# A change to a kernel

A Trainium2 kernel in Tile. Each change is traced through the code before it is run; then its result is given, and at the end why.

## The inputs

From the reference program:

~~~python
kernel_name = 'mk_pixart_seq_d1_seqx_r4_5fe24f'
~~~

The reference program's inputs, by name, type and shape:

~~~text
x: float32 [16, 256, 256]
cond_1024: float32 [16, 256]
ctx_1024: float32 [16, 256, 256]
L0_xcond_W_mod: float32 [256, 1536]
L0_xcond_b_mod: float32 [1536]
L0_xcond_W_qkv: float32 [256, 768]
L0_xcond_b_qkv: float32 [768]
L0_xcond_W_proj: float32 [256, 256]
L0_xcond_b_proj: float32 [256]
L0_xcond_W_qc: float32 [256, 256]
L0_xcond_b_qc: float32 [256]
L0_xcond_W_kvc: float32 [256, 512]
L0_xcond_b_kvc: float32 [512]
L0_xcond_W_cproj: float32 [256, 256]
L0_xcond_b_cproj: float32 [256]
L0_xcond_W_mlp1: float32 [256, 1024]
L0_xcond_b_mlp1: float32 [1024]
L0_xcond_W_mlp2: float32 [1024, 256]
L0_xcond_b_mlp2: float32 [256]
~~~

## The kernel

This version passes the check below. Parts that the changes do not touch are left out, as marked.

~~~python
from collections import defaultdict
from itertools import islice, zip_longest
from contextlib import ExitStack
import concourse.bass as bass
import concourse.tile as tile
from concourse import mybir
from concourse.masks import make_identity
from concourse._compat import with_exitstack
F32 = mybir.dt.float32
F32R = mybir.dt.float32r
AF = mybir.ActivationFunctionType
ALU = mybir.AluOpType
AX = mybir.AxisListType
P = 128
EPS = 1e-6
@with_exitstack
def pixart_block(
    ctx: ExitStack,
    tc: tile.TileContext,
    x, cond, ctxt,
    W_mod, b_mod, W_qkv, W_proj, b_proj, W_qc, W_kvc,
    W_cproj, b_cproj, W_mlp1, W_mlp2, b_mlp2, bias_rows,
    out,
):
    nc = tc.nc
    B, N, H = x.shape
    NH = 16
    HD = H // NH
    SCALE = HD ** -0.5
    NT = N // P
    KC = H // P
    MLP = W_mlp1.shape[1]
    NF = MLP // P
    class InOrder:
        def __init__(self, eng, on):
            self.eng, self.on = eng, on
        def __getattr__(self, op):
            f = getattr(self.eng, op)
            def issue(*a, **k):
                i = f(*a, **k)
                return tc.keep_in_program_order(i) if self.on else i
            return issue
    E_ = {'M': ((-46, -37, -26, -24, -20, -20, -18), (-24, -17, -10, -8, 1, 1, 1), (-3, 1, 4, 7, 9, 9, 9), (8, 11, 13, 15)), 'LN': {'s': 'pool', 'c': 'pool', 'q': 'pool'}, 'ON': (1, 1, 1), 'H': (7, 11, 14, 15), 'AP': 23, 'DV': (1, 2), 'E': (-14, -6, -2, 2), 'HP': (1, 0, 2), 'W1P': [(-9, 2), (-8, 2), (-7, 2), (-6, 2), (-4, 5), (-4, 7), (-3, 1), (-3, 5)], 'W2P': [(-4, 4), (-4, 7), (-3, 2), (-3, 4), (-3, 6), (-3, 7), (-2, 0), (-2, 2), (-2, 4), (-2, 6), (-1, 0)], 'PRE': 'z0qp z0kp load ld2 ld3 rest L0a L0b silu b9 brow turn b2 L0f scale hik lok T0t shift b1 T0h T0l hiq one0a loq hiv bk K0a K0m L1a L1n lov L2a L2b bq K0h K0x K0y L1e K0l K0s Q0a Q0m Q0h Q0x0 Q0y0a T1t Q0l Q0s0 Q0r ldm T1h V0a V0b z1qa T1l bv L2c z1kp L3a L3b L3p L3c K1a K1b', 'SL': {(-1, 0): 'Q1a Q1b K1x K1y K1l K1s', (-1, 1): 'T2t T2h T2p V1a Q1x Q1y Q1l Q1s', (-1, 2): 'V1b rest', (-1, 3): 'rest z2ka', (-1, 4): 'M0 rest one1 ld4', (-1, 5): 'K2a vone', (-1, 6): 'K2m z2qa', (-1, 7): 'cpm2 c1 one2', (0, 0): 'cpm0 rest', (0, 1): 'rest', (0, 4): 'rest', (1, 0): 'rest', (1, 2): 'rest', (1, 4): 'rest'}}
    PE = InOrder(nc.tensor, True)
    ACT, DVE, POOL, SP = (InOrder(e, True) for e in (nc.scalar, nc.vector, nc.gpsimd, nc.sync))
    const = ctx.enter_context(tc.tile_pool(name="const", bufs=1))
    work = ctx.enter_context(tc.tile_pool(name="work", bufs=2))
    dram = ctx.enter_context(tc.tile_pool(name="dram", bufs=2, space=bass.MemoryType.DRAM))
    psum = ctx.enter_context(tc.tile_pool(name="psum", bufs=2, space=bass.MemoryType.PSUM))
    LONG, SHORT = "gen", "tr"
    def ps_gen(name, tag=SHORT):
        return psum.tile([P, 512], F32, tag=tag, name=name, bufs=1 if tag == LONG else 3)
    zw = work.tile([P, 2, 256], F32, tag="R", name="zw", bufs=1)[:, 0]
    DVE.memset(zw, 0.0)
    wz = const.tile([P, P], F32, name="wz")
    DVE.memset(wz, 0.0)
    ident = const.tile([P, P], F32, name="ident")
    make_identity(nc, ident)
    mxs = const.tile([P, 4, 80], F32, name="mxs")
    POOL.memset(mxs, 0.0)
    mxs = [mxs[:, i] for i in range(4)]
    mhalf = const.tile([P, 2], F32, name="mhalf")
    POOL.memset(mhalf, -0.5)
    def gap(pool, n, name):
        pool.tile([P, n // 4], F32, tag=name, name=name, bufs=1)
    APART = 16
    big, qks = [], []
    for i in range(3):
        if i == 2:
            gap(const, 64, "gap_w2")
        t = const.tile([P, 16 * N + APART], F32R, name=f"big{i}")
        big.append(t[:, :16 * N].rearrange("p (s a n) -> p s a n", s=2, n=N))
        qks.append([t[:, c:c + 8 * N].rearrange("p (a n) -> p a n", n=N) for c in (0, 8 * N + APART)])
    vts = [const.tile([P, NT, NH, 32], F32, name=f"v{i}") for i in range(3)]
    wt = const.tile([P, 16 * H + 2 * APART], F32R, name="wself")
    wself = wt[:, :16 * H].rearrange("p (a h) -> p a h", h=H)
    wtok = wt[:, 8 * H + 2 * APART:].rearrange("p (a h) -> p a h", h=H)
    cb = const.tile([P, H], F32, name="cb")
    ones = cb[:8]
    DVE.memset(ones, 1.0)
    sw = work.tile([P, 2, 256], F32, tag="y", name="sw", bufs=1)
# ... lines 82 to 85 left out
    ct_ = work.tile([B, 2, H], F32, tag="qkh", name="c_sb", bufs=3)
# ... lines 87 to 89 left out
    X = {}
    def tok(ap, b):
        return ap[b].rearrange("(t p) h -> p t h", p=P)
    def load_x(b):
        X[b] = work.tile([P, NT, H], F32, tag="x", name=f"x_{b}", bufs=6)
        SP.dma_start(X[b], tok(x, b))
    brow = const.tile([32, P], F32, name="brow")
    def stage(w_ap, c0, name, tag="pt", bufs=5, t=None, q=SP):
        if t is None:
            t = work.tile([P, KC, H], F32, tag=tag, name=name, bufs=bufs)
        q.dma_start(t, w_ap[:, c0:c0 + H].rearrange("(k p) c -> p k c", p=P))
        return t
    def apart(w):
        return w.rearrange("p k (q c) -> p k c q", c=KC)
    def chunks_of(w):
        return w.rearrange("p k (c q) -> p k c q", c=KC)
    def split(hi, lo, src, eng=POOL, hp=0):
        (DVE, POOL, ACT)[E_['HP'][hp]].tensor_copy(hi, src) if E_['HP'][hp] < 2 else ACT.copy(hi, src)
        eng.tensor_tensor(lo, src, hi, ALU.subtract)
    def stage_rows(t, w_ap):
        for i in range(4):
            r = i % 2 * P + i // 2 * 64
            SP.dma_start(t[32 * i:32 * i + 32], w_ap[r:r + 64].rearrange("(g q) c -> q g c", q=32))
    def wtile(name, c):
        return [const.tile([P, KC, c], F32R, name=f"{name}{s}") for s in ("h", "l")]
# ... lines 115 to 118 left out
    cpT = const.tile([P, 12, B], F32, name="cpT")
    bqkv = const.tile([P, 6, B], F32, name="bqkv")
    sc1 = const.tile([P, 2, 2, B], F32, name="sc1")
    bT = const.tile([P, 32], F32, name="bT")
    bP = const.tile([P, 2, 2, KC], F32, name="bP")
    sT = const.tile([P, KC, B], F32, name="sT")
    gd = dram.tile([B, 4, H], F32, name="gd", bufs=1)
    cd = dram.tile([1, H], F32, name="cd", bufs=1)
    st = psum.tile([P, 2, 512], F32, tag="st", name="st", bufs=1)
    sp = psum.tile([P, 2, 512], F32, tag="s", name="s", bufs=1)
    spots = []
    def cols(dst, src, rhs, bias, name, stack=False, more=0.0):
        pst = st[:, len(spots) % 2, 2 * B * len(spots):]
        spots.append(name)
        n = 0
        for w in src:
            for t in range(w.shape[2] // P):
                for k in range(KC):
                    PE.matmul(pst[:, n * B:n * B + P], w[:, k, t::2] if stack else w[:, k, t * P:(t + 1) * P], rhs[:, k],
                              start=(k == 0), stop=(k == KC - 1))
                n += 1
        DVE.scalar_tensor_tensor(dst, pst[:, :n * B].rearrange("p (n b) -> p n b", b=B), more,
                                 bias.unsqueeze(2).to_broadcast([P, n, B]), ALU.add, ALU.add)
    def busy(n, where):
        for _ in range(n):
            PE.matmul(where[:, :P], zw[:, :P], zw[:, :P], start=True, stop=True)
    ts = [work.tile([P, 2, KC, H], F32, tag="pt", name=f"wf{i}", bufs=5) for i in range(3)]
    wm0, wm1, wk, wq, wv = (ts[i // 2][:, i % 2] for i in range(5))
    dummy = const.tile([P, 2], F32, name="dummy")
    def f_load():
        X[0] = work.tile([P, NT, H], F32, tag="x", name="x_0", bufs=6)
        ACT.dma_start(X[0], tok(x, 0))
        for i, r in enumerate((BQKV, BQC)):
            ACT.dma_start(bP[:, i], bias_rows[r:r + 4].rearrange("(s r) (q c) -> (r q) s c", r=2, c=KC))
        stage(W_mod, H, "", t=wm1)
        SP.dma_start(brow, bias_rows)
        stage(W_qkv, H, "", t=wk)
        stage(W_mod, 0, "", t=wm0)
        stage(W_qkv, 0, "", t=wq)
        load_x(1)
        stage(W_qkv, 2 * H, "", t=wv)
    def f_silu():
        ACT.activation(dummy, mhalf, AF.Tanh)
        ACT.activation(th, c_sb, AF.Tanh, scale=0.5)
        DVE.scalar_tensor_tensor(th, th, 1.0, c_sb, ALU.add, ALU.mult)
    def f_turn():
        pst = st[:, 1, 480:]
        for k in range(KC):
            PE.transpose(pst[:, k * B:(k + 1) * B], th[:, k * P:(k + 1) * P], ident[:B, :B])
        for dst in (sw[:, :, :B], sT):
            ACT.mul(dst, pst[:, :KC * B].rearrange("p (k b) -> p k b", k=KC), 0.5)
    def f_brow():
        pst = sp[:, 1, :32]
        PE.transpose(pst[:, :32], brow, ident[:32, :32])
        ACT.copy(bT, pst[:, :32])
    def f_scale():
        cols(sc1[:, 0], [wm1], sw, bT[:, BMOD + 2:BMOD + 4], "scale", more=1.0)
    def f_shift():
        cols(shT[:, :, :B], [wm0], sw, bT[:, BMOD:BMOD + 2], "shift")
    def f_b(i):
        w = (wq, wk, wv)[i]
        cols(bqkv[:, 2 * i:2 * i + 2], [w], shT, bP[:, 0, i] if i < 2 else bT[:, BQKV + 4:BQKV + 6],
             "b" + "qkv"[i], i < 2)
    def f_hi(i):
        src, dst = (wq, wk, wv)[i], (Wq, Wk, Wv)[i][0]
        if i < 2:
            src, dst = apart(src), chunks_of(dst)
        ACT.copy(dst, src)
    def f_lo(i):
        w = (Wq, Wk, Wv)[i]
        if i < 2:
            POOL.tensor_tensor(chunks_of(w[1]), apart((wq, wk)[i]), chunks_of(w[0]), ALU.subtract)
        else:
            POOL.tensor_tensor(w[1], wv, w[0], ALU.subtract)
    def f_mod_load():
        for k, w in ((0, wm0), (2, wm1)):
            stage(W_mod, (3 + k // 2) * H, "", t=w)
    def f_mod(k):
        pst = ps_gen(f"cpm{k}", SHORT)
        for n in range(KC):
            for i in range(KC):
                PE.matmul(pst[:, n * B:(n + 1) * B], (wm0, wm1)[k // 2][:, i, n * P:(n + 1) * P], sT[:, i],
                          start=(i == 0), stop=(i == KC - 1))
        DVE.tensor_tensor(cpT[:, 6 + k:8 + k], pst[:, :KC * B].rearrange("p (n b) -> p n b", b=B),
                          bT[:, BMOD + 6 + k:BMOD + 8 + k].unsqueeze(2).to_broadcast([P, KC, B]), ALU.add)
        if k:
            DVE.tensor_scalar(sc1[:, 1], cpT[:, 8:10], 1.0, None, ALU.add)
    def setup_rest():
        gb = work.tile([B, 2, 2, H], F32, tag="pt", name="gb", bufs=5)
        gA, bb = gb[:, 0], gb[:, 1]
        cs = work.tile([1, 2, H], F32, tag="xg", name="cs")
# ... lines 210 to 219 left out
        ACT.copy(gA[:, 0], pst[:B, :H])
        POOL.tensor_tensor(gA[:, 0], gA[:, 0], bb[:, 0], ALU.add)
        yield
        pst = ps_gen("ps_pb")
        for k in range(KC):
            PE.matmul(pst[:B, :H], bqkv[:, 4 + k], wp[:, k], start=(k == 0), stop=(k == KC - 1))
        ACT.copy(gA[:, 1], pst[:B, :H])
        POOL.tensor_tensor(gA[:, 1], gA[:, 1], bb[:, 1], ALU.add)
        POOL.tensor_tensor(gA[:, 1], gA[:, 1], gA[:, 0], ALU.mult)
        SP.dma_start(gd[:, 0:2], gA)
# ... lines 230 to 235 left out
        ACT.copy(cs, pst[:1, :H])
        POOL.tensor_tensor(bc, cs, bc, ALU.add)
        SP.dma_start(cd, bc)
        yield
# ... lines 240 to 254 left out
    def layernorm(src, name):
        o = Box()
        def stats():
            o.st = work.tile([P, NT, 6], F32, tag="bnst", bufs=4, name=f"st_{name}")
            for t in range(NT):
                DVE.bn_stats(o.st[:, t], src()[:, t])
        def rstd(power=True):
            o.mv = work.tile([P, NT, 2], F32, tag="bnmv", bufs=4, name=f"mv_{name}")
            for t in range(NT):
                DVE.bn_aggr(o.mv[:, t], o.st[:, t])
            o.rs = work.tile([P, NT], F32, tag="rstd", bufs=4, name=f"rs_{name}")
            if power:
                o.pow()
        def pow():
            POOL.tensor_scalar(o.rs, o.mv[:, :, 1], EPS, None, ALU.add)
            POOL.tensor_tensor(o.rs, o.rs, mhalf, ALU.pow)
        def apply(eng=E_['LN'].get(name[0])):
            o.xn = work.tile([P, NT, H], F32, tag="xn", name=f"xn_{name}", bufs=3)
            for t in range(NT):
                if eng == "act":
                    ACT.activation(o.xn[:, t], src()[:, t], AF.Identity, bias=o.nb[:, t:t + 1],
                                   scale=o.rs[:, t:t + 1])
                else:
                    (DVE if eng == "dve" else POOL).tensor_scalar(
                        o.xn[:, t], src()[:, t], o.mv[:, t, 0:1], o.rs[:, t:t + 1],
                        ALU.subtract, ALU.mult)
        def apply_half(t, eng=POOL):
            if t == 0:
                o.xn = work.tile([P, NT, H], F32, tag="xn", name=f"xn_{name}", bufs=3)
                eng.tensor_scalar(o.xn[:, t], src()[:, t], o.mv[:, t, 0:1], o.rs[:, t:t + 1],
                                   ALU.subtract, ALU.mult)
            else:
                ACT.activation(o.xn[:, t], src()[:, t], AF.Identity, bias=o.nb[:, t:t + 1],
                               scale=o.rs[:, t:t + 1])
        def rstd_bias():
            rstd(False)
            o.nb = work.tile([P, NT], F32, tag="rstd", name=f"nb_{name}", bufs=4)
            DVE.tensor_scalar(o.nb, o.mv[:, :, 0], -1.0, None, ALU.mult)
            pow()
            POOL.tensor_tensor(o.nb, o.nb, o.rs, ALU.mult)
        o.rstd_bias = rstd_bias
        def apply_bias():
            o.nb = work.tile([P, NT], F32, tag="rstd", name=f"nb_{name}", bufs=4)
            DVE.scalar_tensor_tensor(o.nb, o.mv[:, :, 0], -1.0, o.rs, ALU.mult, ALU.mult)
        o.apply_half, o.apply_bias = apply_half, apply_bias
        def stat(t):
            if t == 0:
                o.st = work.tile([P, NT, 6], F32, tag="bnst", bufs=4, name=f"st_{name}")
            DVE.bn_stats(o.st[:, t], src()[:, t])
        o.steps, o.pow, o.stat = [stats, rstd, apply], pow, stat
        return o
    def transposed(src, name, scale=None, pool=False):
        o = Box()
        def place():
            o.ps = ps_gen(f"psT_{name}", SHORT)
        def turn(fs=range(KC)):
            if len(fs) == KC:
                place()
            for f in fs:
                for t in range(NT):
                    PE.transpose(o.ps[:, f * N + t * P:f * N + (t + 1) * P],
                                 src()[:, t, f * P:(f + 1) * P], ident)
        def half(h, behind=None):
            rows = slice(64 * h, 64 * h + 64)
            for f in range(KC):
                for t in range(NT):
                    c = f * N + t * P + 64 * h
                    i = PE.transpose(o.ps[:, c:c + 64], src()[rows, t, f * P:(f + 1) * P], ident[rows, rows])
                    if behind is not None:
                        tc.add_manual_dep(i.ins, behind.ins.name, mybir.DependencyInfo(
                            mybir.DependencyClass.Sync, mybir.DependencyReason.DATA), reason="lanes of one bank")
                        behind = None
                    yield i
        o.half = half
        def high():
            hi = work.tile([P, KC, N], F32R, tag="xTh", name=f"xTh_{name}", bufs=4)
            lo = work.tile([P, KC, N], F32R, tag="xTl", name=f"xTl_{name}", bufs=4)
            o.xT = (hi, lo)
            if scale is None:
                ACT.copy(hi.rearrange("p k n -> p (k n)"), o.ps)
            else:
                for f in range(KC):
                    ACT.activation(hi[:, f], o.ps[:, f * N:(f + 1) * N], AF.Identity, scale=scale[f])
        def low():
            hi, lo = o.xT
            if scale is None:
                DVE.tensor_tensor(lo.rearrange("p k n -> p (k n)"), o.ps,
                                  hi.rearrange("p k n -> p (k n)"), ALU.subtract)
            else:
                for f in range(KC):
                    DVE.scalar_tensor_tensor(lo[:, f], o.ps[:, f * N:(f + 1) * N], scale[f],
                                             hi[:, f], ALU.mult, ALU.subtract)
        def full():
            o.y = work.tile([P, KC, N], F32, tag="y", name=f"y_{name}", bufs=1)
            if scale is None:
                ACT.copy(o.y.rearrange("p k n -> p (k n)"), o.ps)
            else:
                for f in range(KC):
                    ACT.activation(o.y[:, f], o.ps[:, f * N:(f + 1) * N], AF.Identity, scale=scale[f])
        def rest_pool():
            hi, lo = o.xT
            POOL.tensor_tensor(lo, o.y, hi, ALU.subtract)
        def low_pool():
            full()
            rest_pool()
        o.full, o.rest_pool, o.place = full, rest_pool, place
        o.parts = [turn, high, low]
        o.low_pool = low_pool
        o.turn, o.high, o.low = turn, high, low_pool if pool else low
        return o
    def mm3(dst, W, f, xT):
        n = 0
        for k in range(KC):
            for a, b in ((W[0], xT[0]), (W[0], xT[1]), (W[1], xT[0])):
                PE.matmul(dst, a[:, k, f * P:(f + 1) * P], b[:, k],
                          start=(n == 0), stop=(n == 3 * KC - 1))
                n += 1
    def mm3_tok(dst, xT, t, W, kn=KC, start=True, stop=True):
        n = 0
        for k in range(kn):
            for a, b in ((xT[0], W[0]), (xT[0], W[1]), (xT[1], W[0])):
                PE.matmul(dst, a[:, k, t * P:(t + 1) * P], b[:, k],
                          start=(start and n == 0), stop=(stop and n == 3 * kn - 1))
                n += 1
    def lane(o, half):
        rows = slice(half * 64, half * 64 + 64)
        for low in (False, True):
            for f in range(2):
                for k in range(KC):
                    for a, b in (((1, 0),) if low else ((0, 0), (0, 1))):
                        xT, W = o.src.xT, o.W
                        x_, w_ = xT[a][rows, k], W[b][rows, k]
                        if o.tok:
                            x_ = x_[:, f * P:(f + 1) * P]
                        else:
                            w_ = w_[:, f * P:(f + 1) * P]
                        i = PE.matmul(o.ps[:, f * N:(f + 1) * N], *((x_, w_) if o.tok else (w_, x_)),
                                      start=o.fresh, stop=(half == 1 and low and k == KC - 1),
                                      skip_group_check=True)
                        if half and o.behind:
                            tc.add_manual_dep(i.ins, o.behind.ins.name, mybir.DependencyInfo(
                                mybir.DependencyClass.Sync, mybir.DependencyReason.DATA), reason="lanes of one bank")
                            o.behind = None
                        o.fresh = False
                        yield
    def begin_of(x):
        x.ps, x.fresh, x.behind = ps_gen(f"ps_{x.name}", LONG if x.tok else SHORT), True, None
    def side_by_side(x, y):
        return [lane(o, half) if o else iter(()) for half, o in enumerate((x, y))]
    def lanes(x, y):
        if x:
            begin_of(x)
        return zip_longest(*side_by_side(x, y))
    def uneven(pair, n0=12, n1=12):
        run(zip_longest(*(islice(p, n) for p, n in zip(pair, (n0, n1)))))
    def run(steps, n=12):
        for _ in islice(steps, n):
            pass
    def to_stack(W, src, bias, dst, which, name):
        o = Box()
        lo_row = (2, 1)[which]
        o.W, o.src, o.tok, o.name = W, src, False, name
        def first():
            o.ps = ps_gen(f"ps_{name}", SHORT)
            mm3(o.ps[:, 0:N], W, 0, src.xT)
        def third():
            mm3(o.ps[:, N:], W, 1, src.xT)
        def second():
            third()
            high()
        def high():
            o.hi = work.tile([P, KC, N], F32R, tag="qkh", name=f"h_{name}", bufs=3)
            for f in range(KC):
                i = ACT.activation(o.hi[:, f], o.ps[:, f * N:(f + 1) * N], AF.Identity, bias=bias[f])
                if f == 0:
                    o.copied = i
        def low():
            if name == "k0":
                gap(work, 64, "gap_l")
            o.lo = work.tile([P, KC, N], F32R, tag="qkl", name=f"l_{name}", bufs=3)
            if name == "k0":
                gap(work, 192 + 128, "gap_mx")
            for f in range(KC):
                DVE.scalar_tensor_tensor(o.lo[:, f], o.ps[:, f * N:(f + 1) * N], bias[f], o.hi[:, f],
                                         ALU.add, ALU.subtract)
        def low_pool():
            o.lo = work.tile([P, KC, N], F32R, tag="qkl", name=f"l_{name}", bufs=3)
            y = work.tile([P, KC, N], F32, tag="y", name=f"y_{name}", bufs=1)
            for f in range(KC):
                ACT.activation(y[:, f], o.ps[:, f * N:(f + 1) * N], AF.Identity, bias=bias[f])
            POOL.tensor_tensor(o.lo, y, o.hi, ALU.subtract)
        def send(part, q=SP):
            row = (0, 3 - lo_row, lo_row)[part]
            q.dma_start(dst[row:row + 4 * 31 + 1:4].bitcast(F32), (o.hi if part < 2 else o.lo).bitcast(F32))
        def send_some(part, gs, q=SP):
            row, src = (0, 3 - lo_row, lo_row)[part], o.hi if part < 2 else o.lo
            for g in gs:
                q.dma_start(dst[row:row + 4 * 31 + 1:4, 2 * g:2 * g + 2].bitcast(F32),
                            src[g:g + 4 * 31 + 1:4].bitcast(F32))
        o.send, o.send_some = send, send_some
        o.parts = [first, second, low]
        o.third = third
        o.low_pool = low_pool
        o.high, o.low = high, low
        o.send_high = lambda: [send(part) for part in range(2)]
        o.send_low = lambda: send(2)
        o.steps = [first, second]
        return o
    def to_v(W, src, vt, name):
        o = Box()
        o.W, o.src, o.tok, o.name = W, src, True, f"v_{name}"
        def first():
            o.ps = ps_gen(f"psv_{name}", LONG)
            mm3_tok(o.ps[:, 0:H], src.xT, 0, W)
        def second():
            mm3_tok(o.ps[:, H:], src.xT, 1, W)
            keep()
        def keep():
            ACT.copy(vt[:, :, :, 0:2 * HD:2], o.ps.rearrange("p (t h i) -> p t h i", t=NT, h=NH))
        o.steps = [first, second]
        o.keep = keep
        return o
    X1 = {}
    G = {}
    X2d = dram.tile([B, N, H], F32, name="x2d", bufs=1)
    def load(u):
        if u.kind == "s":
            load_x(u.b)
        else:
            u.ct = work.tile([P, NT, H], F32, tag="c", name=f"c_{u.b}")
            SP.dma_start(u.ct, tok(ctxt, u.b))
    def bc_t(ap):
        return ap.unsqueeze(1).to_broadcast([P, NT, H])
    def build_pre(u):
        b = u.b
        if u.kind == "s":
            ln = layernorm(lambda: X[b], f"s{b}")
            u.ln = [ln]
            T = transposed(lambda: ln.xn, f"s{b}", [sc1[:, 0, f, b:b + 1] for f in range(KC)])
            u.T = [T]
            u.K = to_stack(Wk, T, [bqkv[:, 2 + f, b:b + 1] for f in range(KC)], u.k, 1, f"k{b}")
            u.Q = to_stack(Wq, T, [bqkv[:, f, b:b + 1] for f in range(KC)], u.q, 0, f"q{b}")
            u.V = to_v(Wv, T, u.v, f"s{b}")
        else:
            lc = layernorm(lambda: u.ct, f"c{b}")
            lx = layernorm(lambda: X1[b], f"q{b}")
            u.ln = [lc, lx]
            Tc = transposed(lambda: lc.xn, f"c{b}", pool=True)
            Tx = transposed(lambda: lx.xn, f"q{b}", pool=True)
            u.T = [Tc, Tx]
            u.K = to_stack(Wkc, Tc, [bP[:, 1, 1, f:f + 1] for f in range(KC)], u.k, 1, f"kc{b}")
            u.Q = to_stack(Wqc, Tx, [bP[:, 1, 0, f:f + 1] for f in range(KC)], u.q, 0, f"qc{b}")
            u.V = to_v(Wvc, Tc, u.v, f"c{b}")
    def build_post(u):
        b, name = u.b, f"{u.kind}{u.b}"
        W = Wp if u.kind == "s" else Wcp
        o = Box()
        def begin():
            if u.kind == "c":
                return
            G[b] = work.tile([P, 2, H], F32, tag="g", name=f"g_{b}", bufs=3)
            SP.dma_start(G[b].rearrange("p a h -> p (a h)"),
                         gd[b, 0:2].rearrange("a h -> (a h)").partition_broadcast(P))
        def gate():
            if u.kind == "c":
                return
            o.xg = work.tile([P, NT, H], F32, tag="xg", name=f"xg_{b}")
            POOL.tensor_tensor(o.xg, X[b], bc_t(G[b][:, 1]), ALU.add)
        def pull_sums(G):
            if G == 0:
                o.U = work.tile([P, KC, N], F32, tag="U", name=f"U_{name}")
                o.S = work.tile([P, 32], F32, tag="S", name=f"S_{name}")
            SP.dma_start(o.S[64 * G:64 * G + 64], u.oT[1:98:32, G])
        def pull_values(G):
            SP.dma_start(o.U[64 * G:64 * G + 64], u.oT[0:P - 1:2, G])
        def pull(G):
            pull_sums(G)
            pull_values(G)
        o.pull_sums, o.pull_values = pull_sums, pull_values
        def recip():
            DVE.reciprocal(o.S, o.S)
        def spread():
            o.rd = dram.tile([2, 4, 2 * N], F32, tag="rd", name=f"rd_{name}")
            SP.dma_start(o.rd, o.S)
        def back():
            o.R = work.tile([P, KC, N], F32, tag="R", name=f"R_{name}", bufs=1)
            SP.dma_start(o.R, o.rd.rearrange("g h n -> (g h) n").unsqueeze(1).to_broadcast([8, HD, 2 * N]))
        def norm(eng=POOL):
            eng.tensor_tensor(o.U, o.U, o.R, ALU.mult)
        aT = Box()
        def high(eng=POOL):
            aT.xT = [work.tile([P, KC, N], F32R, tag=f"xT{c}", name=f"xT{c}_a{name}", bufs=4) for c in "hl"]
            eng.tensor_copy(aT.xT[0], o.U)
        def low(eng=POOL):
            eng.tensor_tensor(aT.xT[1], o.U, aT.xT[0], ALU.subtract)
        def proj(t, tag=LONG):
            if t == 0:
                o.ps = ps_gen(f"psP_{name}", tag)
            mm3_tok(o.ps[:, t * H:(t + 1) * H], aT.xT, t, W)
        def end():
            t1 = work.tile([P, NT, H], F32, tag="t1", name=f"t1_{name}")
            o.t1 = t1
            ACT.copy(t1.rearrange("p t h -> p (t h)"), o.ps)
        def add():
            t1 = o.t1
            if u.kind == "s":
                POOL.tensor_tensor(t1, t1, bc_t(G[b][:, 0]), ALU.mult)
                X1[b] = work.tile([P, NT, H], F32, tag="x1", name=f"x1_{b}", bufs=6)
                POOL.tensor_tensor(X1[b], o.xg, t1, ALU.add)
            else:
                POOL.tensor_tensor(t1, t1, X1[b], ALU.add)
                o.out = t1
        def store():
            if u.kind == "c":
                SP.dma_start(tok(X2d, b), o.out)
        o.W, o.src, o.tok, o.name = W, aT, True, f"P_{name}"
        o.begin, o.gate, o.proj, o.end, o.add, o.store = begin, gate, proj, end, add, store
        o.pull, o.recip, o.spread, o.back, o.norm, o.high, o.low = pull, recip, spread, back, norm, high, low
        o.added = False
        u.post = o
    def heads(g):
        return [(par, 2 * g + j) for j in range(2) for par in range(2)]
# ... lines 577 to 598 left out
    def place_of_max(u, g):
        four = lambda w: w[:, :16].rearrange("p (r a t) -> p r a t", r=2, a=4)
        if u.n == 0 and g < 4:
            return four(mxs[2 + g // 2]), slice(2 * (g % 2), 2 * (g % 2) + 2)
        if g in (1, 2):
            return four(mxs[u.n % 2]), slice(2 * g - 2, 2 * g)
        w = mxs[2 + (u.n - (g == 0)) % 2][:, :16].rearrange("p (i r a t) -> p i r a t", i=2, r=2, a=2)
        return w[:, int(g == 0)], slice(0, 2)
    def m_part(u, hf):
        pst = ps_gen(f"psm_{u.n}_{hf}", SHORT)[:16, :P]
        PE.transpose(pst, mxs[2 + hf][:, :16], ident)
        m_row(pst, (u, 4 * hf, 4))
    def m_half(w, pst, h):
        rows = slice(64 * h, 64 * h + 64)
        PE.transpose(pst[:w.shape[1], rows], w[rows], ident[rows, rows])
    def m_row(pst, *parts):
        m = work.tile([16, P], F32R, tag="m", name="m", bufs=1)
        ACT.mul(m[:pst.shape[0]], pst, -1.0)
        row = 0
        for u, pair, n in parts:
            SP.dma_start(u.q[63:P:64, pair:pair + n, :].bitcast(F32), m[row:row + 4 * n].bitcast(F32))
            row += 4 * n
    def t_part(u, pair, par):
        for c in range(NT):
            PE.matmul(st[:, par, c * N:(c + 1) * N],
                      u.k[par * 64:par * 64 + 64, pair, c * P:(c + 1) * P],
                      u.q[par * 64:par * 64 + 64, pair, :], start=True, stop=True)
            if c == 0:
                yield
        yield
    def exp(u, pair):
        u.pt[pair] = work.tile([P, 2, NT, N], F32, tag="pt", name=f"pt_{u.n}_{pair}", bufs=5)
        ACT.activation(u.pt[pair].rearrange("p r c n -> p (r c n)"), st.rearrange("p r n -> p (r n)"),
                       AF.Exp, scale=SCALE)
    later = []
    def exps():
        for f in later:
            f()
        later.clear()
    def in_turn(*pieces):
        for _ in range(2):
            for f in pieces:
                next(f)
    def begin_o(u, g):
        if u.at_g != g:
            u.at_g = g
            u.po = ps_gen(f"o_{u.n}_{g}", SHORT).rearrange("p (g n) -> p g n", g=2)
    def av_part(u, g):
        if g % 2 == 0:
            begin_o(u, g)
        for c in range(NT):
            for h in range(4):
                par, pair = h // 2, 2 * g + h % 2
                PE.matmul(u.po[h * 32:(h + 1) * 32, g % 2], u.v[:, c, par * 8 + pair], u.pt[pair][:, par, c],
                          start=(c == 0), stop=(c == NT - 1), tile_position=(0, h * 32))
        if g == 3:
            o_out(u, 1)
    def o_out(u, half):
        if True:
            if half == 0:
                u.oT = work.tile([P, 2, 2, N], F32, tag="oT", name=f"oT_{u.n}", bufs=1)
            ACT.copy(u.oT[:, half].rearrange("p g n -> p (g n)"), u.po.rearrange("p g n -> p (g n)"))
    AHEAD = 5
# ... lines 662 to 666 left out
    units = []
    for n, (kind, b) in enumerate(seq):
        u = Box()
        u.n, u.kind, u.b = n, kind, b
        u.v = vts[n % 3]
        u.q, u.k = qks[n % 3]
        u.pt = {}
        u.ready, u.at_g = False, None
        units.append(u)
    nu = len(units)
    M = {}
    order = [0] + list(range(2, B)) + [1]
    def mlp_load(b):
        m = M[b] = Box()
        m.h, m.hT = {}, {}
        m.xt = work.tile([P, NT, H], F32, tag="x", name=f"x2_{b}", bufs=6)
        SP.dma_start(m.xt, tok(X2d, b))
        m.ln = layernorm(lambda: m.xt, f"m{b}")
    def mlp_bias(b):
        POOL.tensor_tensor(M[b].xt, M[b].xt, bc_t(cb), ALU.add)
    def mlp_stats(b):
        M[b].ln.steps[0]()
        M[b].ln.steps[1]()
    def mlp_apply(b):
        M[b].ln.steps[2]("pool" if b < 2 else "dve")
    def mlp_residual(b):
        m = M[b]
        m.g = work.tile([P, 2, H], F32, tag="g", name=f"gm_{b}", bufs=3)
        SP.dma_start(m.g.rearrange("p a h -> p (a h)"),
                     gd[b, 2:4].rearrange("a h -> (a h)").partition_broadcast(P))
        m.xg = work.tile([P, NT, H], F32, tag="xg", name=f"xmg_{b}")
        DVE.tensor_tensor(m.xg, m.xt, bc_t(m.g[:, 1]), ALU.add)
    def mlp_T(b):
        m = M[b]
        pst = m.ps = ps_gen(f"psT_m{b}", SHORT if b == 2 else LONG)
        for f in range(KC):
            for t in range(NT):
                PE.transpose(pst[:, f * N + t * P:f * N + (t + 1) * P],
                             m.ln.xn[:, t, f * P:(f + 1) * P], ident)
    def mlp_xT(b, f):
        m = M[b]
        if f == 0:
            m.y = work.tile([P, KC, N], F32, tag="y", name=f"xTf_m{b}", bufs=1)
            m.xT = [work.tile([P, KC, N], F32R, tag=f"xT{c}", name=f"xT{c}_m{b}", bufs=4) for c in "hl"]
        y, (hi, lo), src = m.y, m.xT, m.ps[:, f * N:(f + 1) * N]
        DVE.tensor_scalar(y[:, f], src, sc1[:, 1, f, b:b + 1], cpT[:, 6 + f, b:b + 1], ALU.mult, ALU.add)
        if b not in E_['DV']:
            ACT.activation(hi[:, f], src, AF.Identity, bias=cpT[:, 6 + f, b:b + 1], scale=sc1[:, 1, f, b:b + 1])
        elif f == KC - 1:
            DVE.tensor_copy(hi, y)
        if f == KC - 1:
            (DVE if b else POOL).tensor_tensor(lo, y, hi, ALU.subtract)
    def mlp_x0(b):
        mlp_xT(b, 0)
    def mlp_x1(b):
        mlp_xT(b, 1)
    NCH = NF // 2
    def in_values(i, t):
        return vts[i][:, t].rearrange("p h i -> p (h i)").rearrange("p (j n) -> p j n", j=2)
    def mlp_first(b, c, park=None):
# ... lines 727 to 729 left out
        if park is not None:
            if isinstance(park[0], str):
                kept = work.tile([P, 2, N], F32, tag=park[0], name=f"hk_{b}_{c}", bufs=park[1])
            else:
                kept = in_values(*park)
            for j in range(2):
                f = BM1 + 2 * c + j
                if b or c == NCH - 1:
                    DVE.tensor_scalar(kept[:, j], ph[:, j], bT[:, f:f + 1], None, ALU.add)
                else:
                    ACT.activation(kept[:, j], ph[:, j], AF.Identity, bias=bT[:, f:f + 1])
            ph = kept
        M[b].h[c] = ph
    def mlp_ahead(b, c):
        ph = M[b].h.pop(c)
        hf = work.tile([P, 2, N], F32, tag="pt", name=f"hf_{b}_{c}", bufs=5)
        hh, hl = (big[0][:, i, 2 * c:2 * c + 2] for i in range(2))
        ACT.activation(hf, ph, AF.Gelu_apprx_tanh)
        yield
        ACT.activation(hh, ph, AF.Gelu_apprx_tanh)
        POOL.tensor_tensor(hl, hf, hh, ALU.subtract)
        M[b].hT[c] = (hh, hl)
        yield
    def mlp_gelu(b, c):
# ... lines 754 to 756 left out
        hf = work.tile([P, 2, N], F32, tag="pt", name=f"hf_{b}_{c}", bufs=5)
        hh = work.tile([P, 2, N], F32R, tag="qkh", name=f"hh_{b}_{c}", bufs=3)
        hl = work.tile([P, 2, N], F32R, tag="qkl", name=f"hl_{b}_{c}", bufs=3)
        for dst in (hf, hh):
# ... lines 761 to 763 left out
            for j in range(2):
                f = BM1 + 2 * c + j
                ACT.activation(dst[:, j], ph[:, j], AF.Gelu_apprx_tanh, bias=bT[:, f:f + 1])
        POOL.tensor_tensor(hl, hf, hh, ALU.subtract)
        M[b].hT[c] = (hh, hl)
    def mlp_second(b, c):
# ... lines 770 to 778 left out
        elif c == NCH - 1:
            t1 = work.tile([P, NT, H], F32, tag="t1", name=f"mt_{b}")
            for t in range(NT):
                DVE.tensor_tensor(t1[:, t], m.po[t], m.g[:, 0], ALU.mult)
            y = work.tile([P, NT, H], F32, tag="x1", name=f"y_{b}", bufs=6)
            DVE.tensor_tensor(y, m.xg, t1, ALU.add)
            SP.dma_start(tok(out, b), y)
    def mlp_last(b):
        m = M[b]
        t1 = work.tile([P, NT, H], F32, tag="t1", name=f"mt_{b}")
        y = work.tile([P, NT, H], F32, tag="x1", name=f"y_{b}", bufs=6)
        for t in range(NT):
            DVE.tensor_tensor(t1[:, t], m.po[t], m.g[:, 0], ALU.mult)
            DVE.tensor_tensor(y[:, t], m.xg[:, t], t1[:, t], ALU.add)
            SP.dma_start(tok(out, b)[:, t], y[:, t])
    W1P, W2P = E_['W1P'], E_['W2P']
    W1 = [wself[:, 8 * i:8 * i + 8].rearrange("p (k c) h -> p k (c h)", k=KC) for i in range(2)]
    W2 = [big[2][:, 0], big[2][:, 1]]
    def mlp_w1():
        wf = []
        SP.dma_start(cb, cd[0].partition_broadcast(P))
        for j in range(4):
            wf.append(stage(W_mlp1, j * H, f"w1_{j}", "x", 6))
            yield
        for j in range(4):
            c = slice(j * H, (j + 1) * H)
            split(W1[0][:, :, c], W1[1][:, :, c], wf[j], hp=1)
            yield
    def mlp_w2():
        wgm = stage(W_mod, 5 * H, "wgm", "g", 3)
        gB, bb = [work.tile([B, 2, H], F32, tag="c", name=n) for n in ("gB", "bb2")]
# ... lines 810 to 813 left out
        for j in range(4):
            wf.append(work.tile([P, 2, H], F32, tag="x", name=f"w2_{j}", bufs=6))
# ... lines 816 to 820 left out
        yield
        DVE.tensor_tensor(gB[:, 0], pst[:B, :H], bb[:, 0], ALU.add)
        POOL.tensor_tensor(gB[:, 1], bb[:, 1], gB[:, 0], ALU.mult)
        SP.dma_start(gd[:, 2:4], gB)
# ... lines 825 to 830 left out
    at = defaultdict(list)
    w1, w2, rest = mlp_w1(), mlp_w2(), setup_rest()
    u0, u1 = units[:2]
    def one_rows(i, q=SP):
        for par in range(2):
            q.dma_start(qks[i][1][par * 64 + 63:par * 64 + 64].bitcast(F32), ones)
    u2 = units[2]
    word = {}
    for n, v in (("0", u0), ("1", u1), ("2", u2)):
# ... lines 840 to 848 left out
        word["T" + n + "a"] = lambda v=v: (v.T[0].turn(), v.T[0].high())
        word["T" + n + "b"] = v.T[0].low
    for n, v in (("0", u0), ("1", u1), ("2", u2)):
        word["T" + n + "t"], word["T" + n + "h"], word["T" + n + "l"] = v.T[0].parts
# ... lines 853 to 895 left out
    for i in range(3):
        for n, f in (("b", f_b), ("hi", f_hi), ("lo", f_lo)):
            word[n + "qkv"[i]] = lambda f=f, i=i: f(i)
    for w in E_['PRE'].split():
# ... lines 900 to 902 left out
    ACT.on, POOL.on, SP.on = E_['ON']
    at_end = defaultdict(list)
    def end(p, f, *a):
        at_end[p // 16 - 1, p % 16].append(lambda: f(*a))
    for b, ps in enumerate(E_['M']):
        for p, f in zip(ps, (mlp_load, mlp_bias, mlp_stats, mlp_apply, mlp_T, mlp_x0, mlp_x1)):
            end(p, f, b)
    for c, p in enumerate(E_['E']):
# ... lines 911 to 913 left out
    def unit(n):
        return units[n] if 0 <= n < nu else None
    def visit(n, k, home=sp, between=None):
        v, e = unit(n + 1), k
        s = []
        if v:
            s = [s_tile(v, e // 2, par, e % 2, par, home) for par in range(2)]
        if n < 0:
            in_turn(*s)
            return
        t = [t_part(units[n], k, par) for par in range(2)]
        in_turn(*s)
        if between:
            between()
        in_turn(*t)
        later.append(lambda: exp(units[n], k))
    held = {}
    def after(a, b):
        tc.add_manual_dep(a.ins, b.ins.name, mybir.DependencyInfo(
            mybir.DependencyClass.Sync, mybir.DependencyReason.DATA), reason="lanes of one bank")
    def in_order(*steps):
        for f in steps:
            i = next(f)
        return i
    def one_and_other(T, pair):
        t = held["T"]
        last = in_order(pair[1], t, pair[1], t)
        mark = DVE.memset(wz[:1, :1], 0.0)
        after(mark, last)
        uneven(pair, 9, 9)
        held["T"] = T.half(1, mark)
    def spare(n, gate=True):
        p1, _, p3 = (v and v.post for v in map(unit, (n - 1, n - 2, n - 3)))
        if p3 and not p3.added:
            p3.add()
        if p1 and gate:
            p1.gate()
    def beat(n, k):
        if n < 0:
            visit(n, k, (st, sp)[k % 2])
            return
        cur, prev, nxt = unit(n), unit(n - 1), unit(n + 1)
        q2, q3, q4 = (v if v and v.n >= m else None
                      for v, m in zip(map(unit, (n + 2, n + 3, n + 4)), (1, 2, 3)))
        p1, p2, p3 = (v and v.post for v in map(unit, (n - 1, n - 2, n - 3)))
        alone = n > nu - 3
        lc = q4 if q4 and q4.kind == "c" else None
        ls = q4 if q4 and q4.kind == "s" else None
        lx = q3 if q3 and q3.kind == "c" else None
        late = lc and lc.b in (0, B - 1)
        if k == 0 and q2:
            q2.K.high()
            q2.K.send_high()
        if k == 2 and q2 and n:
            q2.V.keep()
        if k == 4 and q2:
            q2.Q.high()
            q2.Q.send_high()
        if k == 6:
            if q2 and not n:
                q2.V.keep()
            if p2 and not alone:
                p2.end()
        T0, T1 = q3 and q3.ready and q3.T[0], lx and lx.T[1]
        if k in (2, 3):
            parts = [(cur, 6, 2)] * (n > 0) + [(nxt, 0, 2)] * bool(nxt)
            w, rows_ = mxs[2 + n % 2][:, 8 * (n == 0):], slice(0, 8 * len(parts))
        elif k in (6, 7) and nxt:
            parts, w, rows_ = [(nxt, 2, 4)], mxs[nxt.n % 2], slice(0, 16)
        else:
            parts = None
        if k == 1 and T0:
            T0.place()
            begin_of(q2.Q)
            q2.V.behind = q2.K.copied
            held["QV"] = side_by_side(q2.Q, q2.V)
            held["T"] = T0.half(0)
            in_order(held["T"], held["QV"][1], held["T"])
        if k == 5 and q3 and p2:
            if T1:
                T1.place()
            begin_of(q3.K)
            p2.behind = q2.Q.copied
            held["KP"] = side_by_side(q3.K, p2)
            if T1:
                held["T"] = T1.half(0)
                in_order(held["T"], held["KP"][1], held["T"])
            else:
                uneven(held["KP"], 1, 1)
        def between():
            T, x = (T0, "QV") if k == 2 else (T1, "KP") if k == 6 else (None, None)
            if T:
                t, p = held["T"], held[x][0]
                in_order(p, t, t, p, t, t, p)
            if k in (2, 6) and parts:
                begin_o(cur, 0 if k == 2 else 2)
                m_half(w, cur.po[:, 1, :P], 1)
        visit(n, k, between=between)
        if k == 0:
            exps()
            if prev:
                av_part(prev, 3)
            if n == 0:
                m_part(cur, 1)
            if prev:
                p1.pull_sums(1)
            if q2:
                q2.K.low()
                q2.K.send_low()
            if p2:
                p2.norm()
                p2.high()
                p2.low()
        elif k == 1:
            exps()
            if T0:
                one_and_other(T0, held["QV"])
            else:
                run(lanes(q2 and q2.Q, q2 and n and q2.V))
            if prev:
                p1.pull_values(1)
            v = unit(n + 5)
            if v and n:
                load(v)
            if n > 6:
                cur.post.begin()
            if 3 < n < nu - 3:
                unit(n - 4).post.store()
            if lc:
                lc.ln[0].steps[0]()
            if lx:
                if lx.b in (0, B - 1):
                    lx.ln[1].steps[0]()
                lx.ln[1].steps[1]()
                lx.ln[1].steps[2]()
        elif k == 2:
            exps()
            if cur:
                av_part(cur, 0)
            if q3 and not T0:
                q3.T[0].turn()
            if ls:
                ls.ln[0].steps[0]()
            elif prev:
                p1.recip()
                p1.spread()
            if not (q3 and q3.kind == "c"):
                spare(n)
        elif k == 3:
            if q3:
                q3.T[0].high()
                if q3.kind == "c" and n < nu - 4:
                    q3.T[0].full()
            exps()
            m_half(w, cur.po[:, 1, :P], 0)
            if alone and p2:
                p2.proj(0)
                p2.proj(1)
            elif n:
                run(lanes(p2, q2 and q2.Q))
            else:
                run(lanes(q2.V, q2.Q))
            m_row(cur.po[rows_, 1, :P], *parts)
            if q3 and q3.kind == "s":
                q3.T[0].low()
            if prev and ls:
                p1.recip()
                p1.spread()
            if lx and n == nu - 4:
                lx.T[0].parts[2]()
        elif k == 4:
            exps()
            if alone:
                p2.end()
            if cur:
                av_part(cur, 1)
            if q2:
                q2.Q.low()
                q2.Q.send_low()
            if q3 and q3.kind == "c":
                if n < nu - 4:
                    q3.T[0].rest_pool()
                spare(n, not lc)
        elif k == 5:
            exps()
            if q3 and p2:
                if T1:
                    one_and_other(T1, held["KP"])
                else:
                    uneven(held["KP"], 11, 11)
            else:
                run(lanes(q3 and q3.K, (None if alone else p2) if n else q2.V))
            if cur:
                o_out(cur, 0)
            for l_ in (lc, ls):
                if l_:
                    l_.ln[0].steps[1]()
                    l_.ln[0].steps[2]()
                    l_.ready = True
            if prev:
                p1.back()
        elif k == 6:
            exps()
            if lx:
                lx.T[1].high()
            if cur:
                if n < 7:
                    cur.post.begin()
                av_part(cur, 2)
                cur.post.pull(0)
            if q3 and p2:
                q3.vk = lanes(q3.V, q3.K)
                run(q3.vk, 0 if T1 else 1)
            if p3 and not nxt:
                p3.store()
            if lx:
                if lc:
                    p1.gate()
                    if not late:
                        lc.ln[1].steps[0]()
        elif k == 7:
            exps()
            if lx:
                lx.T[1].parts[2]()
            if nxt:
                m_half(w, cur.po[:, 1, :P], 0)
            run(q3.vk if q3 and p2 else lanes(q3 and q3.V, q3 and q3.K))
            if nxt:
                m_row(cur.po[rows_, 1, :P], *parts)
                if p3 and n > nu - 5:
                    p3.store()
            if late:
                p2.add()
                p2.added = True
            elif lc and not lx:
                lc.ln[1].steps[0]()
            if n == 0:
                load(unit(5))
            if n == nu - 1:
                p2.add()
                p2.store()
    for n in range(-1, nu):
        ACT.on = E_['ON'][0] or n >= nu - 1
        for k in range(8):
            beat(n, k)
            for f in at[n, k]:
                f()
            if (n - nu, k) in W1P:
                next(w1, None)
            if (n - nu, k) in W2P:
                next(w2, None)
            for q in (2 * k, 2 * k + 1):
                for f in at_end[n - nu, q]:
                    f()
    last = units[-1]
    ACT.activation(dummy, mhalf, AF.Gelu_apprx_tanh)
    av_part(last, 3)
    o, o1 = last.post, units[-2].post
    pst = iter([lambda: o.pull(1), lambda: [f(DVE) for f in (o1.norm, o1.high, o1.low)],
                lambda: (o.recip(), o.spread()), lambda: o1.proj(0, SHORT), lambda: o1.proj(1),
                lambda: (o1.end(), o1.add(), o1.store(), o.back()), lambda: None,
                o.norm, o.high, o.low, lambda: None,
                lambda: o.proj(0, SHORT), lambda: o.proj(1), lambda: (o.end(), o.add(), o.store())])
    chunks = [(b, c) for b in order for c in range(NCH)]
    own = len(chunks) - NCH
    ahead = (f for c in range(NCH) for f in mlp_ahead(1, c))
    mlp_first(*chunks[4])
    mlp_gelu(*chunks[0])
    next(pst)()
    mlp_first(*chunks[5])
    next(pst)()
    for i, (b, c) in enumerate(chunks):
        ACT.on = i < E_['AP']
        if i + 1 < len(chunks):
            mlp_gelu(*chunks[i + 1])
        if c == 0 and 1 < b < B - 1:
            mlp_T(b + 1)
            mlp_x0(b + 1)
            mlp_x1(b + 1)
        if i > 3 and i + 2 < own:
            mlp_first(*chunks[i + 2])
        if i > 0:
# ... lines 1196 to 1211 left out
_P = 'L0_xcond_'
_INS = ['x', 'cond_1024', 'ctx_1024'] + [_P + n for n in (
    'W_mod', 'b_mod', 'W_qkv', 'W_proj', 'b_proj', 'W_qc', 'W_kvc',
    'W_cproj', 'b_cproj', 'W_mlp1', 'W_mlp2', 'b_mlp2')] + ['bias_rows']
_OUTS = [((16, 256, 256), 'float32')]
def _layout(inputs):
    import numpy as _np
    def heads_inner(a):
        s = a.shape
        return a.reshape(s[:-1] + (s[-1] // 128, 8, 16)).swapaxes(-1, -2).reshape(s)
# ... lines 1222 to 1229 left out
def kernel(**inputs):
# ... lines 1231 to 1237 left out
    for name, a in _layout(inputs).items():
        arrays[f"in_{name}_dram"] = a
        args.append(nc.dram_tensor(f"in_{name}_dram", a.shape, _mybir.dt.from_np(a.dtype), kind="ExternalInput").ap())
    for i, (shape, dtype) in enumerate(_OUTS):
        dt = _mybir.dt.from_np(_np.dtype(dtype))
        args.append(nc.dram_tensor(f"out_{i}_dram", shape, dt, kind="ExternalOutput").ap())
# ... lines 1244 to 1248 left out
~~~

## The check

Each version is built for the chip and then run in the instruction-level simulator with its race detector on. The run must end, and the outputs must be finite and agree with the reference within bounds. A version can fail by a data race, a semaphore race, a deadlock, NaN or inf, wrong values, a read of memory that it has not written, or a refusal by the build. The simulator fills memory that was never written with NaN and refuses most reads of bytes that still belong to an earlier tile. Tile gives a tile its slot at its first write; tiles of one tag take their slots in the order in which the code first writes them, while other ready work may be reordered; a deadlock over slots is found when the kernel is built.

## Change 1, to the kernel above

~~~diff
--- before.py
+++ after.py
@@ -452,6 +452,15 @@
                 q.dma_start(dst[row:row + 4 * 31 + 1:4, 2 * g:2 * g + 2].bitcast(F32),
                             src[g:g + 4 * 31 + 1:4].bitcast(F32))
         o.send, o.send_some = send, send_some
+        def whole():
+            y = work.tile([P, KC, N], F32, tag="y", name=f"y_{name}", bufs=1)
+            o.y = y[:, 1]
+            ACT.activation(o.y, o.ps[:, N:], AF.Identity, bias=bias[1])
+        def low_shared():
+            o.lo = work.tile([P, KC, N], F32R, tag="qkl", name=f"l_{name}", bufs=3)
+            DVE.scalar_tensor_tensor(o.lo[:, 0], o.ps[:, 0:N], bias[0], o.hi[:, 0], ALU.add, ALU.subtract)
+            POOL.tensor_tensor(o.lo[:, 1], o.y, o.hi[:, 1], ALU.subtract)
+        o.whole, o.low_shared = whole, low_shared
         o.parts = [first, second, low]
         o.third = third
         o.low_pool = low_pool
@@ -1011,6 +1020,8 @@
         visit(n, k, between=between)
         if k == 0:
             exps()
+            if q2:
+                q2.K.whole()
             if prev:
                 av_part(prev, 3)
             if n == 0:
@@ -1018,7 +1029,7 @@
             if prev:
                 p1.pull_sums(1)
             if q2:
-                q2.K.low()
+                q2.K.low_shared()
                 q2.K.send_low()
             if p2:
                 p2.norm()
@@ -1073,26 +1084,27 @@
                 run(lanes(p2, q2 and q2.Q))
             else:
                 run(lanes(q2.V, q2.Q))
+            if prev and ls:
+                p1.recip()
+                p1.spread()
             m_row(cur.po[rows_, 1, :P], *parts)
             if q3 and q3.kind == "s":
                 q3.T[0].low()
-            if prev and ls:
-                p1.recip()
-                p1.spread()
             if lx and n == nu - 4:
                 lx.T[0].parts[2]()
         elif k == 4:
             exps()
             if alone:
                 p2.end()
+            if q3 and q3.kind == "c" and n < nu - 4:
+                q3.T[0].rest_pool()
             if cur:
                 av_part(cur, 1)
             if q2:
-                q2.Q.low()
+                q2.Q.whole()
+                q2.Q.low_shared()
                 q2.Q.send_low()
             if q3 and q3.kind == "c":
-                if n < nu - 4:
-                    q3.T[0].rest_pool()
                 spare(n, not lc)
         elif k == 5:
             exps()
~~~

### Trace

1. The diff, in order.
 - `to_stack` gains `whole` (one "y" tile, bufs=1; ACT writes `y[:, 1]` from `o.ps[:, N:]`) and `low_shared` (one "qkl" tile; DVE writes half 0, POOL writes half 1).
 - k == 0: `q2.K.whole()` is added after `exps()` and before `av_part(prev, 3)`. `q2.K.low()` becomes `low_shared()`.
 - k == 3: `p1.recip()` and `p1.spread()` move ahead of `m_row` and `T[0].low()`.
 - k == 4: `rest_pool()` moves ahead of `av_part(cur, 1)`. `q2.Q.low()` becomes `whole()` plus `low_shared()`.

2. Operands of the new instructions. `o.ps` is one [P, 512] F32 bank with N = 256, so `o.ps[:, N:]` is [P, 256], as are `y[:, 1]`, `hi[:, 1]` and `lo[:, 1]`. ACT may read PSUM. The POOL subtract names `o.lo`, `o.y` and `o.hi`, all in SBUF, so the rule that GpSimd cannot touch PSUM is kept. DVE takes one tensor from PSUM (`o.ps[:, 0:N]`) and one from SBUF. `bias[1]` is a [P, 1] slice in both unit kinds (`bqkv[:, 2 + f, b:b+1]`, `bP[:, 1, 1, f:f + 1]`). The operands are legal.

3. Who writes `o.y` and `o.hi` before they are read? In beat k = 0 the head of `beat` runs `q2.K.high()`, which sets `o.hi`; `whole` then sets `o.y`; `low_shared` reads both. At k = 4 the head runs `q2.Q.high()`, then `whole`, then `low_shared`. Both new calls use the same condition `if q2`. Only `y[:, 1]` is written, and only `y[:, 1]` is read, so the unwritten half 0 is never touched. DVE fills `lo[:, 0]` and POOL `lo[:, 1]`; `send_low` reads the whole tile afterwards, and Tile's tracking gives that DMA both waits.

4. Values. Half 0 is (ps + bias0) − hi0, as before. Half 1 is ACT's fp32 ps + bias1, then minus hi1. `low_pool` forms the same quantity over both halves. Hi is the F32R output of the same activation, so the residual is right up to fp32 rounding. Nothing large can move.

5. Can the single "y" slot deadlock? The printed main-loop users must be listed.
 - k = 0: K.whole, last reader the POOL subtract in the same beat.
 - k = 3: `q3.T[0].full()` when q3 is a "c" unit and n < nu − 4. Its last reader is `rest_pool`.
 - k = 4: Q.whole, last reader the POOL subtract in the same beat.
 - k = 7: `lx.T[1].parts[2]()`. Here `o.parts = [turn, high, low]` binds the inner DVE `low`, not `low_pool`, so it takes no "y".
 The tight place is k = 3 to 4. `full` writes y at k = 3. In the old order Q came before `rest_pool`; with Q.whole there, ACT would have awaited a slot whose reader POOL issues later. The new order puts `rest_pool()` first.

6. Running n = 5 with a "c" q3: ACT order is T0.high, full, exp, the `m_row` mul, exp at k = 4, Q.whole. POOL order is rest_pool, then Q's subtract. Q.whole awaits rest_pool; rest_pool awaits full, earlier on ACT. Every edge goes backwards in code order, so keeping the queues in program order closes no cycle. Is the guard on the moved call identical? `q3 and q3.kind == "c" and n < nu - 4` equals the two nested tests. At n = nu − 4, k = 3 runs `parts[2]` on DVE, and no `full` was called, so no y is outstanding.

7. First trip, n = 0, k = 0: q2 is unit 2. Its K bank was filled by words in slots (−1, 5) and (−1, 6). The earlier y holders are `sw` and the tile of the prelude's word "T2p", which stands at (−1, 1), ahead of n = 0. The word bodies are left out, as are parts of `setup_rest`, whose "rest" steps go on to (1, 4). If it held a y tile across a `yield`, that would matter; the printed lines take "pt" and "xg" only.

8. Last trips: the MLP also takes "y" in `mlp_xT`. For b = 0 the positions −20 and −18 give `p // 16 - 1` = −3 and q = 12 and 14, that is n = nu − 3, k = 6 and k = 7. The last Q.whole is at n = nu − 3, k = 4 (q2 = unit nu − 1), before it; at n = nu − 2, q2 is None. For b = 1, position 1 is n = nu − 1, k = 0, with q2 None. No y call falls between x0 and x1.

9. PSUM bank use. K.ps is now read by ACT three times and by DVE once. Two engines reading one bank × quadrant at once collide; the Trainium skill's PSUM page counts reads against reads. Are they ordered? `o.ps` is one tile, and Tile serializes two engines on one bank of a tensor, so DVE's half-0 read follows `whole`. The same holds for Q at k = 4.

10. PSUM slots under SHORT, three of them. K.ps now has its last readers in ACT and DVE at k = 0, still before `T0.place()` and `begin_of(q2.Q)` at k = 1. Q.ps is done at k = 4, before `begin_of(q3.K)` at k = 5. Slot release covers all accessors, so no new tenant writes early.

11. The row-tile guards. `q2.V.behind = q2.K.copied` and `p2.behind = q2.Q.copied` rest on the f == 0 activation in `high`, which is unchanged. `whole` does not set `copied`. The `mark` memset on DVE in `one_and_other` keeps its explicit edge too. No wait these depend on has been removed; a DVE read of half 1 left, but its order against reuse is now carried by ACT.

12. The move at k = 3. `recip` reads `o.S`, filled by `pull_sums(0)` at k = 6 of the previous unit and `pull_sums(1)` at k = 0; both are issued earlier on SP. `spread` then reads S, and the `m_row` DMAs follow it on SP. `spread` awaits DVE's reciprocal, which awaits nothing later than itself. `back()` at k = 5 still follows, with Tile's wait on `rd`. The condition `prev and ls` is unchanged and the k = 2 branch covers the other case, so it runs once per unit.

13. Pool tags. "qkl" has one tile per call as before, in the order K then Q. "y" keeps its size [P, 2, 256] F32, so SBUF does not grow. `low`'s k0 gaps belong to unit 0, and the loop's q2 starts at unit 2, so the layout is untouched.

14. Weighing. The riskiest new access is Q.whole's write into the single y slot while `full`'s tile may still be held; the moved `q3.T[0].rest_pool()` closes it. The remaining doubt is a y holder in omitted lines. The forecast is that this version will pass.

Verdict before the run: it passes the check (chance of passing: 88 in 100).

### Result

The version passed the check.

## Why change 1 passed

A near version deadlocked:

~~~text
DeadlockException: Deadlock detected!
Tile y_q5_1609 (needed by I-1610, InstActivation from kernel.py::40) is waiting for a slot of tag 'y' of pool 'work' (bufs=1); all of that tag's slots are held by y_c0_1548.
Tile ps_kc0_1619 (needed by I-1639, InstMatmult from kernel.py::40) is waiting for a slot of tag 'tr' of pool 'psum' (bufs=3); all of that tag's slots are held by o_3_0_1517, psT_q0_1618, ps_q5_1451.
If the tiles on a line above must be live at the same time, raise bufs= for their tag or give some of them another tag.
  line 1256, in kernel: with _tile.TileContext(nc, schedule_with_timeline_sim=True) as tc:
~~~

From that version to this one:

~~~diff
--- before.py
+++ after.py
@@ -1097,4 +1097,6 @@
             if alone:
                 p2.end()
+            if q3 and q3.kind == "c" and n < nu - 4:
+                q3.T[0].rest_pool()
             if cur:
                 av_part(cur, 1)
@@ -1104,6 +1106,4 @@
                 q2.Q.send_low()
             if q3 and q3.kind == "c":
-                if n < nu - 4:
-                    q3.T[0].rest_pool()
                 spare(n, not lc)
         elif k == 5:
~~~

The build is the only evidence for slot order, and the message names the tight place. Tag "y" of pool "work" has `bufs=1`. At k == 3 `q3.T[0].full()` makes y_c0; its only reader is the POOL subtract in `rest_pool()`. At k == 4 `q2.Q.whole()` needs that one slot for y_q5. The names fit the beat n = 3: o_3_0 is unit 3's tile, and `q3.K` is kc0.

In the near version `rest_pool()` came after `q2.Q.low_shared()`. POOL is wrapped by `InOrder`, so its queue keeps program order. The subtract of `low_shared` waits for `whole`, `whole` waits for y_c0's slot, and y_c0's reader stands behind that subtract on POOL: a cycle. The PSUM line, ps_kc0 waiting while ps_q5 is held, is likely a consequence, since ps_q5 is still unread by `whole`.

In this version the guarded `q3.T[0].rest_pool()` stands before `q2.Q.whole()`, so y_c0's last reader is ahead of everything that waits for its slot.

The rule fits the message and the stated slot rule: with `bufs=1`, a tile waits for the slot until all accessors of the previous holder are done. The in-order part comes from the code. `K.whole` at k == 0 has no such holder in the printed loop.

On a chip. No chip run of this version is shown, and a pass in the simulator leaves that open.

The trace in hindsight. The forecast was right. Step 5 decided it, by finding that `full` holds y until `rest_pool`; step 6 checked that every edge runs backwards. Step 6's ACT list is incomplete: the head of beat k = 4 issues `q2.Q.high()` between the `m_row` mul and the exp; that write needs no "y" slot, so the conclusion stands. Step 6's trip "Running n = 5 with a "c" q3" was a guess, since the unit order is left out; the message's names fit n = 3 with q3 = c0. Step 7 rested on left-out word bodies and parts of `setup_rest`; the pass settles that no hidden y holder blocks the build. Step 9's bank order rests on Tile's tracking and is settled for the simulator only.

To carry over. When a new user of a `bufs=1` tag is added between a tile's writer and its last reader, check that the last reader is issued before the new user and before anything on the reader's in-order queue that waits for the new user.
